# A change to a kernel

A Trainium2 kernel in raw Bass. Each change is traced through the code before it is run; then its result is given, and at the end why.

## The inputs

From the reference program:

~~~python
kernel_name = 'mk_flamingo_gated_d1_seqx_r4_4faa87'
~~~

The reference program's inputs, by name, type and shape:

~~~text
x: float32 [8, 512, 256]
ctx_1024: float32 [8, 512, 256]
g_xattn: float32 [1]
g_ffn: float32 [1]
L0_xattn_wq: float32 [256, 256]
L0_xattn_bq: float32 [256]
L0_xattn_wk: float32 [256, 256]
L0_xattn_bk: float32 [256]
L0_xattn_wv: float32 [256, 256]
L0_xattn_bv: float32 [256]
L0_xattn_wo: float32 [256, 256]
L0_xattn_bo: float32 [256]
L0_xattn_pos_bias: float32 [512, 512]
L0_xattn_gamma: float32 [256]
L0_xattn_beta: float32 [256]
L0_xattn_w1: float32 [256, 1024]
L0_xattn_b1: float32 [1024]
L0_xattn_w2: float32 [1024, 256]
L0_xattn_b2: float32 [256]
L0_ffn_W_r: float32 [256, 256]
L0_ffn_W_k: float32 [256, 256]
L0_ffn_W_v: float32 [256, 256]
L0_ffn_mu_r: float32 [256]
L0_ffn_mu_k: float32 [256]
~~~

## The kernel

This version passes the check below. Parts that the changes do not touch are left out, as marked.

~~~python
from contextlib import ExitStack
import concourse.bass as bass
from concourse import mybir
F32 = mybir.dt.float32
F32R = mybir.dt.float32r
ALU = mybir.AluOpType
ACT = mybir.ActivationFunctionType
AX_X = mybir.AxisListType.X
P = 128
BATCH = 8
T = 512
D = 256
# ... lines 13 to 15 left out
TT = T // P
DC = D // P
# ... lines 18 to 22 left out
FAR = 64 + TT
# ... lines 24 to 32 left out
def flamingo_gated_block(nc, A_x, A_ctx, A_vec, A_rows, A_far, A_pos, A_wk, A_wq, A_wv, A_wo,
                         A_w1, A_w2, A_fk, A_fr, A_fv, out):
    ctx = ExitStack()
    with ctx:
        def sb(name, cols, dt=F32):
            return ctx.enter_context(nc.sbuf_tensor(name, [P, cols], dt))[:, :]
        def sem(name):
            return ctx.enter_context(nc.semaphore(name))
        ident = sb("ident", P)
# ... lines 42 to 44 left out
        gamma_t = sb("gamma_t", D)
        beta_t = sb("beta_t", D)
        bo_rows = sb("bo_rows", D)
        gamma_rows = sb("gamma_rows", D)
        bias_rows = sb("bias_rows", D)
        minus_half, minus_one, eps_col = sb("minus_half", TT), sb("minus_one", TT), sb("eps_col", TT)
        unit_cols = [PAIR] * (NU - 1) + [DC * D]
# ... lines 52 to 55 left out
        far_in = sb("far_in", 2 * TT * FAR)
        tile_rows = sb("tile_rows", TT * FAR, F32R)
        far_c = sb("far_c", T, F32R)
        c_col = sb("c_col", TT)
        sums, sums_r = sb("sums", D), sb("sums_r", D, F32R)
        ek_sums = sb("ek_sums", DC * TT)
        ek_rows = sb("ek_rows", DC * 96)
        pos_nmax = sb("pos_nmax", TT)
        emb = [sb(f"emb{p}", TT * D) for p in range(2)]
        norm = sb("norm", TT * D)
# ... lines 66 to 69 left out
        ek_hi, ek_lo = sb("ek_hi", TT * D, F32R), sb("ek_lo", TT * D, F32R)
        y_hi, y_lo = ek_hi, ek_lo
        ev_hi, ev_lo = sb("ev_hi", TT * D, F32R), sb("ev_lo", TT * D, F32R)
        sq_hi, sq_lo = ev_hi, ev_lo
        res = sb("res", TT * D)
        val = res
        a_t = sb("a_t", DC * T)
        a_rows = [sb(f"a_rows{p}", TT * D) for p in range(2)]
# ... lines 78 to 81 left out
        x_beta = sb("x_beta", TT * D)
        x1 = sb("x1", TT * D)
        xn_t = sb("xn_t", DC * (T + 1))
        x_in = sb("x_in", TT * D)
# ... lines 86 to 89 left out
        out_sb = sb("out_sb", TT * D)
        stage = [hid[0], hid[1], x1, out_sb]
        UNIT_STAGE = [0, 1, 0, 1, 2, 3, 2, 3]
        KINDS = ("head", "mid", "ff", "fin")
# ... lines 94 to 101 left out
        ps = ctx.enter_context(nc.psum_tensor("ps", [P, 4 * PAIR], F32))
        def bank(pair, b=0, n=512):
            o = pair * PAIR + 512 * b
            return ps[:, o:o + n]
        def pair(k):
            return ps[:, k * PAIR:(k + 1) * PAIR]
        x_landed, ctx_landed, again_landed, out_stored = (sem("x_landed"), sem("ctx_landed"), sem("again_landed"),
                                                             sem("out_stored"))
        vec_landed, rows_landed, far_landed = sem("vec_landed"), sem("rows_landed"), sem("far_landed")
        tile_rows_done, c_col_done, far_masked, far_turned = (sem("tile_rows_done"), sem("c_col_done"),
                                                              sem("far_masked"), sem("far_turned"))
        far_hi_done, far_lo_done = sem("far_hi_done"), sem("far_lo_done")
        ek_summed, ek_rows_done = sem("ek_summed"), sem("ek_rows_done")
        sums_done, sums_kept, sums_hi_done, sums_lo_done = (sem("sums_done"), sem("sums_kept"), sem("sums_hi_done"),
                                                            sem("sums_lo_done"))
        unit_landed = [sem(f"unit_landed{u}") for u in range(NU)]
        pos_landed = [sem(f"pos_landed{u}") for u in range(2)]
        ident_set, const_set, dve_const, act_const = sem("ident_set"), sem("const_set"), sem("dve_const"), sem("act_const")
        w_hi_done, w_lo_done = sem("w_hi_done"), sem("w_lo_done")
        pos_masked, pos_max_done, pos_exp_done = sem("pos_masked"), sem("pos_max_done"), sem("pos_exp_done")
        pos_turned, ew_hi_done, ew_lo_done = sem("pos_turned"), sem("ew_hi_done"), sem("ew_lo_done")
        st_done = {k: sem(f"st_{k}_done") for k in KINDS}
        mv_done = {k: sem(f"mv_{k}_done") for k in KINDS}
        ve_done = {k: sem(f"ve_{k}_done") for k in KINDS}
        rs_done = {k: sem(f"rs_{k}_done") for k in KINDS}
        nmr_done = {k: sem(f"nmr_{k}_done") for k in KINDS}
        norm_done = {k: sem(f"norm_{k}_done") for k in ("head", "mid", "fin")}
        emb_bo_done, ff_sum_done = sem("emb_bo_done"), sem("ff_sum_done")
        a_scaled_done, a_rows_done = sem("a_scaled_done"), sem("a_rows_done")
        emb_done, emb_turned, emb_hi_done, emb_lo_done = (sem("emb_done"), sem("emb_turned"), sem("emb_hi_done"),
                                                          sem("emb_lo_done"))
        k_done, kmax_done, kshift_done, kbias_done = sem("k_done"), sem("kmax_done"), sem("kshift_done"), sem("kbias_done")
        ek_done, v_done, q_done, val_done, tanh_q_done, gate_q_done = (sem("ek_done"), sem("v_done"), sem("q_done"),
                                                                     sem("val_done"), sem("tanh_q_done"), sem("gate_q_done"))
        ek_turned, ek_hi_done, ek_lo_done = sem("ek_turned"), sem("ek_hi_done"), sem("ek_lo_done")
        ev_done, ev_hi_done, ev_lo_done = sem("ev_done"), sem("ev_hi_done"), sem("ev_lo_done")
# ... lines 138 to 144 stand in the diff
        hid_hi_done, hid_lo_done, w2_done, ff_half_done = (sem("hid_hi_done"), sem("hid_lo_done"), sem("w2_done"),
                                                           sem("ff_half_done"))
        x_beta_done, scaled_done, x1_done = sem("x_beta_done"), sem("scaled_done"), sem("x1_done")
        fin_turned, xn_t_done, delta_done = sem("fin_turned"), sem("xn_t_done"), sem("delta_done")
        xk_done, xr_done = sem("xk_done"), sem("xr_done")
        xk_hi_done, xk_lo_done, xr_hi_done, xr_lo_done = (sem("xk_hi_done"), sem("xk_lo_done"), sem("xr_hi_done"),
                                                              sem("xr_lo_done"))
        fk_done, fr_done, fv_done = sem("fk_done"), sem("fr_done"), sem("fv_done")
        relu_k_done, sq_done, sq_hi_done, sq_lo_done, tanh_r_done = (sem("relu_k_done"), sem("sq_done"), sem("sq_hi_done"),
                                                                   sem("sq_lo_done"), sem("tanh_r_done"))
        gated_done, out_done = sem("gated_done"), sem("out_done")
        def after(eng, s, count):
            if not isinstance(count, int) or count > 0:
                eng.wait_ge(s, count)
        def most(count, top):
            return min(count, top) if isinstance(count, int) else count
        def has(n):
            return not isinstance(n, int) or 0 <= n < BATCH
        def f32(ap):
            return ap.bitcast(F32)
        def tile(ap, a, n=D):
            return ap[:, a * n:(a + 1) * n]
        def low(eng, dst, src, hi, ready, count, done):
            eng.wait_ge(ready, count)
            eng.tensor_tensor(dst, src, f32(hi), ALU.subtract).then_inc(done, 1)
# ... lines 170 to 179 left out
        def make_emb(eng, n, p):
            eng.wait_ge(ctx_landed, 16 * (n + 1))
            eng.wait_ge(norm_done["head"], TT * (n + 1))
            eng.tensor_tensor(emb[p], norm, emb[p], ALU.add).then_inc(emb_done, 1)
        def is_last(n):
            return isinstance(n, int) and n == BATCH - 1
        def delta_buf(n):
            return x_beta if is_last(n) else out_sb
        def delta_of(eng, n, chunks=range(DC)):
# ... lines 189 to 192 left out
            for c in chunks:
                o = c * (T + 1)
                eng.wait_ge(xn_t_done, DC * n + c + 1)
                eng.tensor_tensor(tile(delta_buf(n), c, T), xn_t[:, o + 1:o + 1 + T], xn_t[:, o:o + T],
                                  ALU.subtract).then_inc(delta_done, 1)
# ... lines 198 to 203 left out
        def x1_of(n):
            return emb[BATCH % 2] if is_last(n) else x1
# ... lines 206 to 213 left out
        def ew_window(j):
            return bank(2 + j // 2, j % 2)[:, window(j):window(j) + WIN]
        HP = [0, 2, 0, 1]
# ... lines 217 to 220 left out
        def load_unit(eng, u):
            dst = stage[UNIT_STAGE[u]]
# ... lines 223 to 235 left out
        def _(sp):
            def batch_dma(sb_tile, dram, n):
                return sb_tile.rearrange("p (b a d) -> p b a d", b=1, a=TT), rows_of(dram, n)
            def load_x(n):
                if has(n - 4) and not (isinstance(n, int) and n < 4):
                    sp.wait_ge(sq_lo_done, n - 3)
                after(sp, norm_done["head"], TT * n)
                sp.dma_start(*batch_dma(x_in, A_x, n)).then_inc(x_landed, 16)
            def load_ctx(n, p):
                after(sp, res_done, n - 1)
                after(sp, emb_done, n)
                sp.dma_start(*batch_dma(emb[p], A_ctx, n)).then_inc(ctx_landed, 16)
# ... lines 248 to 257 left out
            sp.dma_start(far_in, A_far).then_inc(far_landed, 16)
            for k, row in ((2, bo_rows), (0, gamma_t), (0, gamma_rows), (1, beta_t), (3, bias_rows)):
                sp.dma_start(row, A_rows[:, k * D:(k + 1) * D]).then_inc(rows_landed, 16)
# ... lines 261 to 268 left out
            def step(i, p):
# ... lines 270 to 274 left out
                if isinstance(i, int) and i == 0:
# ... lines 276 to 289 left out
        def _(pool):
            def stats(kind, n):
# ... lines 292 to 294 left out
                pool.tensor_tensor(ve[kind], mvs[:, 1], eps_col, ALU.add).then_inc(ve_done[kind], 1)
# ... lines 296 to 299 left out
                else:
                    after(pool, norm_done[kind], TT * n)
# ... lines 302 to 304 left out
            def with_row(dst, src, row, op, done):
                r = row.rearrange("p (o d) -> p o d", o=1).to_broadcast([P, TT, D])
                pool.tensor_tensor(dst.rearrange("p (a d) -> p a d", a=TT), src.rearrange("p (a d) -> p a d", a=TT), r, op
                                   ).then_inc(done, 1)
            def add_row(ap, row, done):
                with_row(ap, ap, row, ALU.add, done)
            def scale_a(n, p):
                pool.wait_ge(norm_done["mid"], TT * (n + 1))
                after(pool, ff_sum_done, DC * (n - 1))
                with_row(a_rows[p], norm, gamma_rows, ALU.mult, a_scaled_done)
# ... lines 315 to 317 left out
            def emb_plus_bo(n, p):
                pool.wait_ge(emb_turned, n + 1)
                pool.wait_ge(rows_landed, 16 * 5)
                add_row(emb[p], bo_rows, emb_bo_done)
# ... lines 322 to 327 left out
            pool.memset(ident, 0.0).then_inc(ident_set, 1)
            pool.wait_ge(ident_set, 1)
            pool.affine_select(out=ident, in_=ident, compare_op=ALU.not_equal, fill=1.0, base=0,
# ... lines 331 to 335 left out
            stats("head", 0)
            for u in range(2):
                v = stage[2 + u].rearrange("p (a j) -> p a j", a=2)
                pool.wait_ge(pos_landed[u], 16)
                pool.affine_select(out=v, in_=v, compare_op=ALU.is_gt, fill=0.0, base=BAND + 2 * u * P,
                                   pattern=[[P, 2], [-1, T]], channel_multiplier=1).then_inc(pos_masked, 1)
                pool.wait_ge(pos_masked, 2 * u + 1)
                pool.affine_select(out=v, in_=v, compare_op=ALU.is_gt, fill=0.0, base=BAND - 2 * u * P,
                                   pattern=[[-P, 2], [1, T]], channel_multiplier=-1).then_inc(pos_masked, 1)
            emb_plus_bo(0, 0)
            stats("head", 1)
            make_emb(pool, 1, 1)
            def step(i, p):
# ... lines 349 to 359 left out
                if not (isinstance(i, int) and i == 0):
# ... lines 361 to 370 left out
                if has(e):
                    stats("head", e)
                if has(b):
                    stats("ff", b)
                if has(e):
                    make_emb(pool, e, p)
# ... lines 377 to 391 left out
        def _(dve):
# ... lines 393 to 396 left out
                if between is not None:
                    between()
                dve.wait_ge(st_done[kind], TT * (n + 1))
                after(dve, ve_done[kind], 2 * n)
                if kind == "ff":
                    after(dve, scaled_done, TT * n)
                dve.memset(held, 0.0)
                for a in range(TT):
                    dve.bn_aggr(tile(mv[kind], a, 2), tile(st[kind], a, HD)).then_inc(mv_done[kind], 1)
            def head_stats(n):
                dve.wait_ge(x_landed, 16 * (n + 1))
                row_stats("head", n, x_in)
            def emb_low(n):
                dve.wait_ge(emb_hi_done, n + 1)
                dve.tensor_tensor(emb_lo, pair(0), f32(emb_hi), ALU.subtract).then_inc(emb_lo_done, 1)
            def key_max(n, src=1):
                dve.wait_ge(k_done, n + 1)
                after(dve, kshift_done, n)
                dve.tensor_reduce(kmax, pair(src).rearrange("p (c t) -> p c t", c=DC), AX_X, ALU.max).then_inc(kmax_done, 1)
                dve.wait_ge(kmax_done, n + 1)
                after(dve, kbias_done, n)
                dve.tensor_tensor(kshift, kmax, vec[:, C_BK:C_BK + DC], ALU.add).then_inc(kshift_done, 1)
# ... lines 419 to 424 stand in the diff
                after(dve, norm_done["mid"], TT * n)
                dve.tensor_copy(val, pair(src)).then_inc(val_done, 1)
            def sum_keys(n):
                after(dve, ek_rows_done, n)
                for c in range(DC):
                    dve.wait_ge(ek_done, DC * n + c + 1)
                    dve.tensor_reduce(tile(ek_sums, c, TT), tile(ek_t, c, T).rearrange("p (j t) -> p j t", j=TT), AX_X,
                                      ALU.add).then_inc(ek_summed, 1)
                dve.wait_ge(ek_summed, DC * (n + 1))
                after(dve, sums_done, 2 * n)
# ... lines 435 to 443 stand in the diff
                dve.wait_ge(w_hi_done, u + 1)
                n = unit_cols[u]
                dve.tensor_tensor(w_lo[u][:, :n], stage[UNIT_STAGE[u]][:, :n], f32(w_hi[u])[:, :n],
                                  ALU.subtract).then_inc(w_lo_done, 1)
            def sums_low(n, part):
                dve.wait_ge(sums_hi_done, 2 * n + part + 1)
                src = sums if part == 1 else bank(2, 0, D)
                dve.tensor_tensor(sums_r[64:FAR], src[64:FAR], f32(sums_r)[64:FAR], ALU.subtract).then_inc(sums_lo_done, 1)
            def recip(n, c):
                dve.wait_ge(den_done, DC * n + c + 1)
                if c == 0:
                    dve.wait_ge(ek_turned, n + 1)
                dve.reciprocal(tile(y, c, T), bank(1, c)).then_inc(recip_done, 1)
            def make_y(n):
                for c in range(DC):
                    dve.wait_ge(num_done, DC * n + c + 1)
                    dve.wait_ge(recip_done, DC * n + c + 1)
                    dve.tensor_tensor(tile(y, c, T), bank(2, c), tile(y, c, T), ALU.mult).then_inc(ratio_done, 1)
                dve.wait_ge(gate_q_done, n + 1)
                for c in range(DC):
                    dve.wait_ge(ratio_done, DC * n + c + 1)
                    dve.scalar_tensor_tensor(out=tile(y, c, T), in0=tile(y, c, T), scalar=vec[:, C_BV + c:C_BV + c + 1],
                                             in1=tile(gate_q, c, T), op0=ALU.add, op1=ALU.mult).then_inc(y_done, 1)
            def scale_ff(n):
# ... lines 468 to 472 left out
                for a in range(TT):
                    dve.scalar_tensor_tensor(out=tile(x1_of(n), a), in0=tile(res, a), scalar=mv["ff"][:, 2 * a:2 * a + 1],
                                             in1=gamma_t, op0=ALU.subtract, op1=ALU.mult).then_inc(scaled_done, 1)
            def finish_x1(n):
                dve.wait_ge(rs_done["ff"], n + 1)
                dve.wait_ge(x_beta_done, n + 1)
                for a in range(TT):
                    dve.wait_ge(scaled_done, TT * n + a + 1)
                    dve.scalar_tensor_tensor(out=tile(x1_of(n), a), in0=tile(x1_of(n), a), scalar=rs["ff"][:, a:a + 1],
                                             in1=tile(x_beta, a), op0=ALU.mult, op1=ALU.add).then_inc(x1_done, 1)
            def ff_sum(n, p):
                after(dve, norm_done["mid"], most(TT * (n + 2), TT * BATCH))
                dve.wait_ge(a_rows_done, n + 1)
                for h in range(2):
                    dve.wait_ge(*((ff_half_done, n + 1) if h == 0 else (w2_done, NQ * (n + 1))))
                    dve.tensor_tensor(tile(res, h, 2 * D), bank(3, h), tile(a_rows[p], h, 2 * D), ALU.add
# ... lines 489 to 495 left out
            def normalise_tiles(kind, src, tiles):
                for a in tiles:
                    dve.tensor_scalar(tile(norm, a), tile(src, a), rs[kind][:, a:a + 1], nmr[kind][:, a:a + 1],
                                      ALU.mult, ALU.add).then_inc(norm_done[kind], 1)
            def normalise_fin(n):
                dve.wait_ge(mid_turned, most(n + 2, BATCH))
                dve.wait_ge(emb_done, most(n + 4, BATCH))
# ... lines 503 to 505 left out
            def mixed(n, dst, mu, done, chunks):
                for c in chunks:
                    dve.wait_ge(delta_done, DC * n + c + 1)
                    dve.scalar_tensor_tensor(out=tile(dst, c, T), in0=tile(delta_buf(n), c, T), scalar=vec[:, mu + c:mu + c + 1],
                                             in1=xn_t[:, c * (T + 1):c * (T + 1) + T], op0=ALU.mult, op1=ALU.add
                                             ).then_inc(done, 1)
            def mix_k(n, chunks=range(DC)):
                dve.wait_ge(norm_done["head"], most(TT * (n + 4), TT * BATCH))
# ... lines 514 to 519 left out
            def gate_ffn(n, parts=1, h=0):
                def part(ap):
# ... lines 522 to 524 left out
                dve.scalar_tensor_tensor(out=part(out_of(n)), in0=part(xr_of(n)), scalar=1.0, in1=part(pair(0)),
                                         op0=ALU.add, op1=ALU.mult).then_inc(gated_done, 1)
            def make_out(n, parts=1, h=0):
                def part(ap):
                    return tile(ap, h, PAIR // parts)
                dve.wait_ge(gated_done, n + h + 1)
                dve.scalar_tensor_tensor(out=part(out_of(n)), in0=part(out_of(n)), scalar=gates[:, 1:2],
                                         in1=part(x1_of(n)), op0=ALU.mult, op1=ALU.add).then_inc(out_done, 1)
            def attention_sum(n, p):
# ... lines 534 to 537 left out
                dve.tensor_tensor(res, pair(2), emb[p], ALU.add).then_inc(res_done, 1)
                dve.wait_ge(res_done, n + 1)
                row_stats("mid", n, res)
            def first_attention_sum():
                dve.wait_ge(emb_bo_done, 1)
                dve.wait_ge(ev_lo_done, 1)
                for h in range(2):
                    dve.wait_ge(*((wo_half_done, 1) if h == 0 else (wo_done, 1)))
                    dve.tensor_tensor(tile(res, h, 2 * D), bank(2, h), tile(emb[0], h, 2 * D), ALU.add
                                      ).then_inc(*((res_half_done, 1) if h == 0 else (res_done, 1)))
                    dve.wait_ge(*((res_half_done, 1) if h == 0 else (res_done, 1)))
                    for a in range(2 * h, 2 * h + 2):
                        dve.bn_stats(tile(st["mid"], a, HD), tile(res, a)).then_inc(st_done["mid"], 1)
                dve.wait_ge(st_done["mid"], TT)
                dve.memset(held, 0.0)
                for a in range(TT):
                    dve.bn_aggr(tile(mv["mid"], a, 2), tile(st["mid"], a, HD)).then_inc(mv_done["mid"], 1)
            def make_a(n):
                dve.wait_ge(mid_turned, n + 1)
                after(dve, a_hi_done, DC * n)
                after(dve, a_lo_done, n)
                for c in range(DC):
                    dve.tensor_scalar(tile(a_t, c, T), bank(2, c), vec[:, C_GAMMA + c:C_GAMMA + c + 1],
                                      vec[:, C_BETA + c:C_BETA + c + 1], ALU.mult, ALU.add).then_inc(a_done, 1)
            def a_low(n):
                dve.wait_ge(a_hi_done, DC * (n + 1))
                dve.tensor_tensor(a_lo, a_t, f32(a_hi), ALU.subtract).then_inc(a_lo_done, 1)
            def relu_half(n, q):
                j = NQ * n + q
                dve.wait_ge(w1_done, j + 1)
                after(dve, hid_lo_done, j - 1)
                dve.tensor_scalar(hid[q % 2][:, 0:512], bank(HP[q], 0), vec[:, C_B1 + 2 * q:C_B1 + 2 * q + 1], 0.0,
                                  ALU.add, ALU.max).then_inc(relu_dve_done, 1)
            dve.memset(ek_rows, 0.0).then_inc(const_set, 1)
            dve.memset(xn_t[:, 0:1], 0.0).then_inc(const_set, 1)
            dve.memset(xn_t[:, T + 1:T + 2], 0.0).then_inc(const_set, 1)
# ... lines 574 to 592 stand in the diff
                v = tile(far_in, TT + a, FAR)
                dve.tensor_scalar(v, v, c_col[:, a:a + 1], None, ALU.mult).then_inc(far_masked, 1)
            keep_values(0, 3)
            for j in range(TT):
# ... lines 597 to 605 stand in the diff
            dve.tensor_scalar(gamma_t, gamma_t, gates[:, 0:1], None, ALU.mult).then_inc(dve_const, 1)
            dve.wait_ge(dve_const, 2)
            dve.tensor_scalar(beta_t, beta_t, gates[:, 0:1], None, ALU.mult).then_inc(dve_const, 1)
            dve.tensor_scalar(gates[:, 1:2], gates[:, 2:3], 0.5, None, ALU.mult).then_inc(dve_const, 1)
            dve.wait_ge(dve_const, 4)
            def step(i, p):
                a, b, d, e = i - 2, i - 1, i + 1, i + 2
                first = isinstance(i, int) and i == 0
                sums_low(i, 0)
                recip(i, 0)
                if has(a):
                    mix_k(a, [0])
                sums_low(i, 1)
                if has(a):
                    mix_k(a, [1])
                if has(d):
                    emb_low(d)
                recip(i, 1)
                if has(a):
                    mix_r(a)
                make_y(i)
                if first:
                    unit_low(2)
# ... lines 629 to 631 left out
                if has(d) and not first:
                    key_max(d)
                if isinstance(i, int) and i == 1:
# ... lines 635 to 644 left out
                if first:
                    key_max(d, 3)
                    dve.wait_ge(emb_done, 2)
# ... lines 648 to 655 left out
                if has(e) and not first:
                    head_stats(e)
                if has(b):
                    ff_sum(b, 1 - p)
                make_a(i)
                if first:
                    head_stats(e)
                if has(b):
                    ff_stats(b, lambda: a_low(i))
                else:
                    a_low(i)
                if first:
                    unit_low(4)
                    unit_low(5)
                if has(b):
                    scale_ff(b)
                relu_half(i, 0)
                if first:
                    sum_keys(d)
                if has(b):
                    finish_x1(b)
                    fin_stats(b)
                relu_half(i, 1)
                if has(d):
                    keep_values(d)
# ... lines 681 to 687 stand in the diff
            delta_of(dve, a)
            mix_k(a)
            xk_low(dve, a)
            relu_half(b, 3)
            mix_r(a)
            dve.wait_ge(w2_done, NQ * b + 3)
            hidden_low(dve, b, 3)
            ff_sum(b, b % 2)
            ff_stats(b)
            scale_ff(b)
            finish_x1(b)
            fin_stats(b)
            sq_low(dve, a)
            normalise_fin(b)
            dve.wait_ge(sq_lo_done, a + 1)
            delta_of(dve, b)
            mix_k(b)
            mix_r(b, [0])
            xk_low(dve, b)
            mix_r(b, [1])
            gate_ffn(a)
            xr_low(dve, b)
# ... lines 710 to 716 left out
        def _(act):
            def normalise_tile(kind, src, a):
                act.activation(tile(norm, a), tile(src, a), ACT.Identity, bias=nmr[kind][:, a:a + 1],
                               scale=rs[kind][:, a:a + 1]).then_inc(norm_done[kind], 1)
            def normalise(kind, n, src):
                if kind == "head":
                    after(act, mid_turned, n - 1)
                    after(act, a_scaled_done, n - 1)
                    after(act, emb_done, n)
                elif kind == "mid":
                    after(act, fin_turned, DC * (n - 1))
                    after(act, emb_done, most(n + 2, BATCH))
                else:
                    act.wait_ge(mid_turned, most(n + 2, BATCH))
                    act.wait_ge(a_scaled_done, most(n + 2, BATCH))
                    act.wait_ge(emb_done, most(n + 4, BATCH))
                act.wait_ge(nmr_done[kind], n + 1)
                short = kind == "mid" and isinstance(n, int) and n == 0
                for a in range(FIN_DVE if kind == "fin" else 0, TT - FIRST_DVE if short else TT):
                    normalise_tile(kind, src, a)
            def unit_high(u):
                act.wait_ge(unit_landed[u], unit_count(u))
                n = unit_cols[u]
                act.activation(w_hi[u][:, :n], stage[UNIT_STAGE[u]][:, :n], ACT.Copy).then_inc(w_hi_done, 1)
            def emb_high(n):
                act.wait_ge(emb_turned, n + 1)
                act.activation(emb_hi, pair(0), ACT.Copy).then_inc(emb_hi_done, 1)
            def exp_keys(n, src=1):
                act.wait_ge(kbias_done, n + 1)
                after(act, y_lo_done, n)
                for c in range(DC):
                    act.activation(tile(ek_t, c, T), bank(src, c), ACT.Exp, bias=kbias[:, c:c + 1]).then_inc(ek_done, 1)
            def tanh_q(n, src=1):
                act.wait_ge(q_done, n + 1)
                after(act, y_done, DC * n)
                for c in range(DC):
                    act.activation(tile(gate_q, c, T), bank(src, c), ACT.Tanh, bias=half_bq[:, c:c + 1], scale=0.5
                                   ).then_inc(tanh_q_done, 1)
            def sigmoid_q(n):
                act.wait_ge(tanh_q_done, DC * (n + 1))
                act.activation(gate_q, gate_q, ACT.Copy, bias=0.5, scale=0.5).then_inc(gate_q_done, 1)
            def ek_high(n):
                act.wait_ge(ek_turned, n + 1)
                after(act, wo_done, n)
                act.activation(ek_hi, pair(0), ACT.Copy).then_inc(ek_hi_done, 1)
            def key_sums_high(n):
                act.wait_ge(sums_done, 2 * n + 1)
                after(act, num_done, DC * n)
                act.activation(sums_r[0:FAR], bank(2, 0, D)[0:FAR], ACT.Copy).then_inc(sums_hi_done, 1)
            def keep_sums(n):
                act.wait_ge(sums_done, 2 * n + 2)
                after(act, sums_lo_done, 2 * n)
                act.activation(sums[0:FAR], bank(2, 1, D)[0:FAR], ACT.Copy).then_inc(sums_kept, 1)
                act.wait_ge(den_done, DC * (n + 1))
                act.wait_ge(sums_kept, n + 1)
                act.activation(sums_r[0:FAR], sums[0:FAR], ACT.Copy).then_inc(sums_hi_done, 1)
            def ev_high(n):
                act.wait_ge(ev_done, n + 1)
                after(act, fv_done, n - 2)
                act.activation(ev_hi, val, ACT.Copy).then_inc(ev_hi_done, 1)
            def turned_copy(n):
                after(act, xr_done, DC * n)
                for c in range(DC):
                    o = c * (T + 1) + 1
                    act.wait_ge(fin_turned, DC * n + c + 1)
                    act.activation(xn_t[:, o:o + T], bank(2, c), ACT.Copy).then_inc(xn_t_done, 1)
            def mixed_high(n):
                for c in range(DC):
                    act.wait_ge(xk_done, DC * n + c + 1)
                    act.activation(tile(xk_hi, c, T), tile(xk, c, T), ACT.Copy).then_inc(xk_hi_done, 1)
            def mixed_r_high(n):
                act.wait_ge(xr_done, DC * (n + 1))
                act.activation(xr_hi, xr_of(n), ACT.Copy).then_inc(xr_hi_done, 1)
# ... lines 790 to 796 left out
            def square_high(n):
                act.wait_ge(sq_done, n + 1)
                act.wait_ge(num_done, most(DC * (n + 3), DC * BATCH))
                act.activation(sq_hi, xk, ACT.Copy).then_inc(sq_hi_done, 1)
            def y_high(n):
                act.wait_ge(y_done, DC * (n + 1))
                act.activation(y_hi, y, ACT.Copy).then_inc(y_hi_done, 1)
            def a_high(n):
                after(act, w1_done, NQ * n)
                for c in range(DC):
                    act.wait_ge(a_done, DC * n + c + 1)
                    act.activation(tile(a_hi, c, T), tile(a_t, c, T), ACT.Copy).then_inc(a_hi_done, 1)
            def relu_half(n, q):
# ... lines 810 to 812 left out
                act.activation(hid[q % 2][:, 512:PAIR], bank(HP[q], 1), ACT.Relu,
                               bias=vec[:, C_B1 + 2 * q + 1:C_B1 + 2 * q + 2]).then_inc(relu_act_done, 1)
            def hidden_high(n, q):
# ... lines 816 to 819 left out
                act.activation(hid_hi[q % 2], hid[q % 2], ACT.Copy).then_inc(hid_hi_done, 1)
            act.wait_ge(ident_set, 2)
            act.activation(c_col, ident[:, 0:TT], ACT.Tanh).then_inc(c_col_done, 1)
            act.wait_ge(x_landed, 16)
            for u in range(2):
                act.dma_start(stage[2 + u].rearrange("p (a j) -> p a j", a=2),
                              A_pos.rearrange("(a p) j -> p a j", p=P)[:, 2 * u:2 * u + 2]).then_inc(pos_landed[u], 16)
            load_unit(act, 1)
            act.wait_ge(nmr_done["head"], 1)
            for a in range(TT - FIRST_DVE):
                normalise_tile("head", x_in, a)
            unit_high(0)
            emb_high(0)
            act.wait_ge(vec_landed, 16)
            act.activation(half_bq, vec[:, C_BQ:C_BQ + DC], ACT.Copy, scale=0.5).then_inc(act_const, 1)
            act.activation(gates[:, 0:1], vec[:, C_GX:C_GX + 1], ACT.Tanh).then_inc(act_const, 1)
            act.activation(gates[:, 2:3], vec[:, C_GF:C_GF + 1], ACT.Tanh).then_inc(act_const, 1)
            unit_high(1)
            act.wait_ge(far_landed, 16)
            act.activation(tile_rows, far_in[:, 0:TT * FAR], ACT.Copy).then_inc(tile_rows_done, 1)
            for u in range(2):
                act.wait_ge(pos_max_done, u + 1)
                for a in range(2):
                    v = tile(stage[2 + u], a, T)
                    act.activation(v, v, ACT.Exp, bias=pos_nmax[:, 2 * u + a:2 * u + a + 1]).then_inc(pos_exp_done, 1)
                if u == 0:
                    unit_high(2)
                    exp_keys(0)
            act.wait_ge(c_col_done, 1)
            act.activation(c_col, pos_nmax, ACT.Exp).then_inc(c_col_done, 1)
            act.wait_ge(act_const, 1)
            tanh_q(0, 2)
            ek_high(0)
            for j in range(TT):
# ... lines 854 to 860 stand in the diff
            sigmoid_q(0)
            unit_high(3)
            def step(i, p):
                a, b, d, e = i - 2, i - 1, i + 1, i + 2
                first = isinstance(i, int) and i == 0
                if first:
                    unit_high(4)
                if has(b):
                    hidden_high(b, 1)
                if has(d):
                    after(act, v_done, d)
                    emb_high(d)
                keep_sums(i)
                if isinstance(i, int) and i == 1:
                    unit_high(6)
                    unit_high(7)
                if has(a):
                    mixed_high(a)
                if first:
                    unit_high(5)
                if has(a):
                    mixed_r_high(a)
                    relu_k(a)
# ... lines 884 to 901 left out
                if has(e):
                    normalise("head", e, x_in)
# ... lines 904 to 941 left out
        def _(pe):
            def mm(o, s, m, start, stop):
                return pe.matmul(o, s, m, start=start, stop=stop, skip_group_check=True)
            def turn(dst, src, done, by_chunk=False):
                for c in range(DC):
                    for a in range(TT):
                        last = pe.transpose(bank(dst, c)[:, a * P:(a + 1) * P],
                                            src[:, D * a + c * P:D * a + (c + 1) * P], ident)
                    if by_chunk or c == DC - 1:
                        last.then_inc(done, 1)
            def turn_back(dst, src, done):
                for a in range(TT):
                    for c in range(DC):
                        last = pe.transpose(tile(pair(dst), a)[:, c * P:(c + 1) * P],
                                            src[:, T * c + a * P:T * c + (a + 1) * P], ident)
                last.then_inc(done, 1)
            def unit(u, k):
                return w_hi[u][:, 512 * k:512 * (k + 1)], w_lo[u][:, 512 * k:512 * (k + 1)]
            def channels_out(dst, w, act_hi, act_lo, lo_ready, lo_count, done, hi_ready=None, hi_count=0):
                hi, lo = w
                for k in range(DC):
                    if hi_ready is not None:
                        pe.wait_ge(hi_ready, hi_count + k + 1)
                    for c in range(DC):
                        for r in (hi, lo):
                            mm(bank(dst, c), r[:, D * k + c * P:D * k + (c + 1) * P], tile(act_hi, k, T),
                               k == 0 and r is hi, False)
                pe.wait_ge(lo_ready, lo_count)
                for c in range(DC):
                    for k in range(DC):
                        last = mm(bank(dst, c), hi[:, D * k + c * P:D * k + (c + 1) * P], tile(act_lo, k, T),
                                  False, k == DC - 1)
                last.then_inc(done, 1)
            def rows_out(dst, w, act_hi, act_lo, lo_ready, lo_count, done, half_done=None, between=None):
# ... lines 976 to 983 left out
                def low_part(tiles):
                    for a in tiles:
                        o = tile(pair(dst), a)
                        for k in range(DC):
                            s = act_lo[:, T * k + a * P:T * k + (a + 1) * P]
                            last = mm(o, s, tile(hi, k), False, a % 2 == 1 and k == DC - 1)
                    return last
# ... lines 991 to 1005 left out
            def turn_emb(n, p):
                pe.wait_ge(emb_done, n + 1)
                after(pe, ev_done, n)
                turn(0, emb[p], emb_turned)
# ... lines 1010 to 1029 left out
            def near(dst, c, part, ew, first=False):
                for j in range(TT):
                    o = bank(dst, c)[:, window(j):window(j) + WIN]
                    for w in ew:
                        mm(o, part[:, D * j + c * P:D * j + (c + 1) * P], tile(w, j, WIN),
                           first and j == 0 and w is ew[0], False)
            def weigh(n, part, dst, hi, lo, lo_ready, done):
                near(dst, 0, hi, (ew_hi, ew_lo), True)
                if part == 0:
                    pe.wait_ge(lo_ready, n + 1)
                    near(dst, 0, lo, (ew_hi,))
                    after(pe, xn_t_done, DC * (n - 1))
                    relus_read(NQ * (n - 1) + 2)
                    pe.wait_ge(ek_rows_done, n + 1)
                    for c in range(DC):
                        last = pe.transpose(bank(2, 0)[0:FAR, c * P:(c + 1) * P], ek_rows[:, 96 * c:96 * c + FAR], ident)
                else:
                    o = bank(2, 1, D)[0:FAR]
                    for p in (hi, lo):
                        if p is lo:
                            pe.wait_ge(lo_ready, n + 1)
                        for j in range(TT):
                            last = mm(o, tile(tile_rows, j, FAR), tile(p, j), p is hi and j == 0, p is lo and j == TT - 1)
                last.then_inc(sums_done, 1)
# ... lines 1054 to 1059 stand in the diff
                pe.wait_ge(sums_lo_done, 2 * n + part + 1)
                for c in range(DC):
                    mm(bank(dst, c), sums_r[0:FAR, c * P:(c + 1) * P], far_c[0:FAR], False, True).then_inc(done, 1)
            def hidden(n, q, hi_count=None):
                for k in range(DC):
                    if hi_count is not None:
                        pe.wait_ge(a_hi_done, hi_count + k + 1)
                    for b in range(2):
                        m = 2 * q + b
                        for w in (w_hi, w_lo):
                            mm(bank(HP[q], b), w[2 + k][:, m * P:(m + 1) * P], tile(a_hi, k, T), k == 0 and w is w_hi, False)
                pe.wait_ge(a_lo_done, n + 1)
                for b in range(2):
                    m = 2 * q + b
                    for k in range(DC):
                        last = mm(bank(HP[q], b), w_hi[2 + k][:, m * P:(m + 1) * P], tile(a_lo, k, T), False, k == DC - 1)
                last.then_inc(w1_done, 1)
            def add_hidden(n, q):
                r = q % 2
                def add(part, act_part, a, last_part):
                    for b in range(2):
                        m = 2 * q + b
                        s = act_part[:, T * b + a * P:T * b + (a + 1) * P]
                        for w in part:
                            o = mm(tile(pair(3), a), s, tile(w[4 + m // 4], m % 4),
                                   q == 0 and a % 2 == 0 and b == 0 and part is hi_lo and w is w_hi,
                                   last_part and q == NQ - 1 and a % 2 == 1 and b == 1)
# ... lines 1087 to 1091 left out
                for a in range(TT):
                    add(hi_lo, hid_hi[r], a, False)
                pe.wait_ge(hid_lo_done, NQ * n + q + 1)
                for a in range(TT):
                    last = add(hi_only, hid_lo[r], a, True)
                    if q == NQ - 1 and a == TT // 2 - 1:
                        last.then_inc(ff_half_done, 1)
                last.then_inc(w2_done, 1)
            def turn_fin(n):
                pe.wait_ge(norm_done["fin"], TT * (n + 1))
                relus_read(most(NQ * (n + 1) + 2, NQ * BATCH))
                turn(2, norm, fin_turned, by_chunk=True)
            def ffn_k(n):
                pe.wait_ge(emb_lo_done, most(n + 4, BATCH))
                channels_out(key_pair(n), unit(6, 0), xk_hi, xk_lo, xk_lo_done, n + 1, fk_done, xk_hi_done, DC * n)
            def ffn_r(n):
                pe.wait_ge(ratio_done, most(DC * (n + 3), DC * BATCH))
                pe.wait_ge(xn_t_done, DC * (n + 1))
                pe.wait_ge(xr_hi_done, n + 1)
                rows_out(2, unit(6, 1), xr_hi, xr_lo, xr_lo_done, n + 1, fr_done)
            def ffn_v(n, between=None):
                pe.wait_ge(sq_hi_done, n + 1)
                relus_read(most(NQ * (n + 1) + 3, NQ * BATCH))
# ... lines 1115 to 1121 stand in the diff
            pe.wait_ge(w_lo_done, 2)
            values(0, 3)
            pe.wait_ge(ek_done, DC)
            turn_keys(0)
            pe.wait_ge(pos_exp_done, TT)
            for u in range(2):
                pe.wait_ge(*((tanh_q_done, DC) if u == 0 else (val_done, 1)))
                for b in range(2):
                    for a in range(TT):
                        j = 2 * u + b
                        last = pe.transpose(bank(2 + u, b)[:, a * P:(a + 1) * P],
                                            stage[2 + a // 2][:, T * (a % 2) + j * P:T * (a % 2) + (j + 1) * P], ident)
# ... lines 1134 to 1140 stand in the diff
                first = isinstance(i, int) and i == 0
                pe.wait_ge(ek_hi_done, i + 1)
# ... lines 1143 to 1150 stand in the diff
                pe.wait_ge(ev_hi_done, i + 1)
                pe.wait_ge(sums_lo_done, 2 * i + 1)
                weigh(i, 1, 2, ev_hi, ev_lo, ev_lo_done, num_done)
                if has(b):
                    add_hidden(b, 1)
                if has(a):
                    if isinstance(a, int) and a == 0:
                        pe.wait_ge(w_lo_done, NU)
                    ffn_k(a)
                if first:
                    keys(d, 3)
                    queries(d, keys_in=3)
                elif has(d):
                    keys(d)
                if has(a):
                    ffn_r(a)
                if has(b):
                    if has(a):
                        pe.wait_ge(sq_done, a + 1)
                    pe.wait_ge(emb_lo_done, most(b + 3, BATCH))
                    hidden(b, 2)
                if has(a):
                    pe.wait_ge(tanh_r_done, a + 1)
# ... lines 1174 to 1186 left out
                pe.wait_ge(norm_done["mid"], TT * (i + 1))
                turn(2, norm, mid_turned)
# ... lines 1189 to 1230 left out
_SHAPE = (BATCH, T, D)
def kernel(x, ctx_1024, g_xattn, g_ffn, L0_xattn_wq, L0_xattn_bq, L0_xattn_wk, L0_xattn_bk, L0_xattn_wv, L0_xattn_bv,
# ... lines 1233 to 1242 left out
    rows = np.broadcast_to(np.concatenate([np.asarray(v) for v in (L0_xattn_gamma, L0_xattn_beta, L0_xattn_bo, L0_xattn_b2)])[None, :],
                           (P, 4 * D))
    far = np.zeros((P, 2, TT, FAR), np.float32)
# ... lines 1246 to 1265 left out
~~~

## The check

Each version is built for the chip and then run in the instruction-level simulator with its race detector on. The run must end, and the outputs must be finite and agree with the reference within bounds. A version can fail by a data race, a semaphore race, a deadlock, NaN or inf, wrong values, a read of memory that it has not written, or a refusal by the build. The simulator fills memory that was never written with NaN and refuses most reads of bytes that still belong to an earlier tile.

## Change 1, to the kernel above

~~~diff
--- before.py
+++ after.py
@@ -138,7 +138,7 @@
         den_done, num_done, recip_done, ratio_done = sem("den_done"), sem("num_done"), sem("recip_done"), sem("ratio_done")
         y_done, y_hi_done, y_lo_done = sem("y_done"), sem("y_hi_done"), sem("y_lo_done")
         wo_half_done, fv_half_done = sem("wo_half_done"), sem("fv_half_done")
-        res_half_done = sem("res_half_done")
+        res_half_done, emb_half_done = sem("res_half_done"), sem("emb_half_done")
         wo_done, res_done, mid_turned = sem("wo_done"), sem("res_done"), sem("mid_turned")
         a_done, a_hi_done, a_lo_done = sem("a_done"), sem("a_hi_done"), sem("a_lo_done")
         w1_done, relu_dve_done, relu_act_done = sem("w1_done"), sem("relu_dve_done"), sem("relu_act_done")
@@ -419,6 +419,10 @@
                 dve.wait_ge(kshift_done, n + 1)
                 after(dve, ek_done, DC * n)
                 dve.tensor_tensor(kbias, vec[:, C_BK:C_BK + DC], kshift, ALU.subtract).then_inc(kbias_done, 1)
+            def pos_max(u):
+                dve.wait_ge(pos_masked, 2 * u + 2)
+                dve.tensor_reduce(pos_nmax[:, 2 * u:2 * u + 2], stage[2 + u].rearrange("p (a j) -> p a j", a=2), AX_X,
+                                  ALU.max, negate=True).then_inc(pos_max_done, 1)
             def keep_values(n, src=1):
                 dve.wait_ge(v_done, n + 1)
                 after(dve, scaled_done, TT * (n - 1))
@@ -435,9 +439,10 @@
                 dve.tensor_copy(ek_rows.rearrange("p (c k r) -> p c k r", c=DC, k=3)[:, :, :, 0:TT],
                                 ek_sums.rearrange("p (c k j) -> p c k j", c=DC, k=1).to_broadcast([P, DC, 3, TT])
                                 ).then_inc(ek_rows_done, 1)
-            def key_parts(n):
+            def keys_low(n):
                 dve.wait_ge(ek_hi_done, n + 1)
                 dve.tensor_tensor(ek_lo, pair(0), f32(ek_hi), ALU.subtract).then_inc(ek_lo_done, 1)
+            def weigh_values(n):
                 dve.wait_ge(val_done, n + 1)
                 dve.tensor_tensor(val, pair(0), val, ALU.mult).then_inc(ev_done, 1)
             def unit_low(u):
@@ -574,19 +579,21 @@
             head_stats(0)
             dve.wait_ge(nmr_done["head"], 1)
             normalise_tiles("head", x_in, range(TT - FIRST_DVE, TT))
-            make_emb(dve, 0, 0)
+            dve.wait_ge(ctx_landed, 16)
+            dve.wait_ge(norm_done["head"], TT)
+            for h in range(2):
+                v = tile(emb[0], h, 2 * D)
+                dve.tensor_tensor(v, tile(norm, h, 2 * D), v, ALU.add
+                                  ).then_inc(*((emb_half_done, 1) if h == 0 else (emb_done, 1)))
             unit_low(0)
+            pos_max(0)
             emb_low(0)
             unit_low(1)
-            for u in range(2):
-                dve.wait_ge(pos_masked, 2 * u + 2)
-                dve.tensor_reduce(pos_nmax[:, 2 * u:2 * u + 2], stage[2 + u].rearrange("p (a j) -> p a j", a=2), AX_X,
-                                  ALU.max, negate=True).then_inc(pos_max_done, 1)
-                if u == 0:
-                    head_stats(1)
-                    key_max(0)
+            key_max(0)
+            pos_max(1)
             dve.wait_ge(const_set, 3)
             sum_keys(0)
+            head_stats(1)
             dve.wait_ge(far_landed, 16)
             dve.wait_ge(c_col_done, 2)
             for a in range(TT):
@@ -597,9 +604,10 @@
                 dve.wait_ge(ew_hi_done, j + 1)
                 dve.tensor_tensor(tile(ew_lo, j, WIN), ew_window(j), f32(tile(ew_hi, j, WIN)), ALU.subtract
                                   ).then_inc(ew_lo_done, 1)
+            keys_low(0)
             dve.wait_ge(far_hi_done, 1)
-            dve.tensor_tensor(far_c[32:64], bank(1)[32:64], f32(far_c)[32:64], ALU.subtract).then_inc(far_lo_done, 1)
-            key_parts(0)
+            dve.tensor_tensor(far_c[32:64], bank(1, 1)[32:64], f32(far_c)[32:64], ALU.subtract).then_inc(far_lo_done, 1)
+            weigh_values(0)
             dve.wait_ge(act_const, 3)
             dve.wait_ge(rows_landed, 16 * 5)
             dve.tensor_tensor(bias_rows, bias_rows, beta_t, ALU.add).then_inc(dve_const, 1)
@@ -681,7 +689,8 @@
                 if has(b):
                     normalise_fin(b)
                 if has(d):
-                    key_parts(d)
+                    keys_low(d)
+                    weigh_values(d)
             run_steps(dve, step)
             a, b = BATCH - 2, BATCH - 1
             relu_half(b, 2)
@@ -854,7 +863,7 @@
                 act.wait_ge(pos_turned, j // 2 + 1)
                 act.activation(tile(ew_hi, j, WIN), ew_window(j), ACT.Copy).then_inc(ew_hi_done, 1)
             act.wait_ge(far_turned, 1)
-            act.activation(far_c[0:FAR], bank(1)[0:FAR], ACT.Copy).then_inc(far_hi_done, 1)
+            act.activation(far_c[0:FAR], bank(1, 1)[0:FAR], ACT.Copy).then_inc(far_hi_done, 1)
             normalise("head", 1, x_in)
             key_sums_high(0)
             ev_high(0)
@@ -1054,6 +1063,9 @@
                 if part == 1:
                     near(dst, 0, lo, (ew_hi,))
                     pe.wait_ge(sums_kept, n + 1)
+                if isinstance(n, int) and n == 0 and part == 0:
+                    pe.wait_ge(tile_rows_done, 1)
+                    pe.wait_ge(far_lo_done, 1)
                 near(dst, 1, hi, (ew_hi, ew_lo), True)
                 near(dst, 1, lo, (ew_hi,))
                 pe.wait_ge(sums_hi_done, 2 * n + part + 1)
@@ -1115,7 +1127,13 @@
                 rows_out(0, unit(7, 0), sq_hi, sq_lo, sq_lo_done, n + 1, fv_done,
                          fv_half_done if isinstance(n, int) and n >= BATCH - 2 else None, between)
             pe.wait_ge(ident_set, 2)
-            turn_emb(0, 0)
+            for h in range(2):
+                pe.wait_ge(*((emb_half_done, 1) if h == 0 else (emb_done, 1)))
+                for c in range(DC):
+                    for a in range(2 * h, 2 * h + 2):
+                        last = pe.transpose(bank(0, c)[:, a * P:(a + 1) * P],
+                                            emb[0][:, D * a + c * P:D * a + (c + 1) * P], ident)
+            last.then_inc(emb_turned, 1)
             pe.wait_ge(w_lo_done, 1)
             keys(0)
             queries(0, 2)
@@ -1134,7 +1152,7 @@
                 last.then_inc(pos_turned, 1)
             pe.wait_ge(far_masked, TT)
             for a in range(TT):
-                last = pe.transpose(bank(1)[0:FAR, a * P:(a + 1) * P], tile(far_in, TT + a, FAR), ident)
+                last = pe.transpose(bank(1, 1)[0:FAR, a * P:(a + 1) * P], tile(far_in, TT + a, FAR), ident)
             last.then_inc(far_turned, 1)
             def step(i, p):
                 a, b, d = i - 2, i - 1, i + 1
@@ -1143,8 +1161,6 @@
                 pe.wait_ge(val_done, i + 1)
                 if first:
                     pe.wait_ge(ew_lo_done, TT)
-                    pe.wait_ge(tile_rows_done, 1)
-                    pe.wait_ge(far_lo_done, 1)
                 weigh(i, 0, 1, ek_hi, ek_lo, ek_lo_done, den_done)
                 if has(d):
                     turn_emb(d, 1 - p)
~~~

### Trace

1. The hunks in order.
- Semaphores: `emb_half_done` is added.
- DVE: a helper `pos_max(u)` holds the reduce over `stage[2 + u]` into `pos_nmax`.
- DVE: `key_parts` is split into `keys_low` (pair 0 into `ek_lo`) and `weigh_values` (pair 0 times `val`).
- DVE prologue: the first embedding is made in halves of 512 columns. `pos_max(0)` moves before `emb_low(0)`, `pos_max(1)` after `key_max(0)`, and `head_stats(1)` after `sum_keys(0)`.
- DVE: `keys_low(0)` moves before the far subtract, which now reads `bank(1, 1)`; `weigh_values(0)` comes after it.
- DVE step: the two calls are adjacent.
- ACT: the far copy reads `bank(1, 1)`.
- PE `weigh`: for n = 0, part 0, waits on `tile_rows_done` and `far_lo_done` stand before the chunk-1 `near`.
- PE prologue: the first turn of the embedding is in halves.
- PE: the far transposes write `bank(1, 1)`, and the two waits leave `step`.

2. Semaphore supply. The Trainium skill's overview gives the 256 hardware semaphores on the core, of which some are reserved. The printed declarations come to roughly 140 (20 of them from the five KINDS dictionaries, 8 from `unit_landed`), so one more fits.

3. First embedding on DVE. `make_emb(dve, 0, 0)` waited for `ctx_landed` 16 and `norm_done["head"]` 4, and the inline code waits for the same. Half 0 writes emb[0] columns 0:512 and increments `emb_half_done` to 1. Half 1 writes 512:1024 and increments `emb_done` to 1. Together they cover TT*D = 1024 columns, and the in-place operand is the same view for input and output.

4. Does any reader on `emb_done` 1 touch half 0 without order? PE takes tiles a = 0, 1 after `emb_half_done` 1 and a = 2, 3 after `emb_done` 1. With D = 256 the tile offsets are 0, 256 and 512, 768, so each read lies in its own half. PE reading half 0 while DVE writes half 1 touches disjoint columns. Pool's `emb_plus_bo(0, 0)` rewrites emb[0] after `emb_turned` 1, which comes from the final transpose (c = 1, a = 3). The tensor page states that matmuls finish in program order, so all eight have read by then.

5. `norm` is overwritten by ACT's `normalise("head", 1, x_in)`, which waits for `emb_done` 1, the second half only. Is the first half's read of `norm` covered? ACT also waits for `nmr_done["head"]` 2. Pool produces that in `stats("head", 1)`, after `emb_plus_bo(0, 0)` waited for `emb_turned`, and PE raised that only after its wait on `emb_half_done` 1. The chain of semaphores covers half 0 without relying on DVE queue order.

6. Transposes into bank(0, 0) and bank(0, 1). The order is c=0 a=0,1; c=1 a=0,1; c=0 a=2,3; c=1 a=2,3. Columns `a * P` for a = 0..3 fill 512 per bank. A later transpose may clear written bits in the bank, but the PSUM page says data is not cleared and nothing here accumulates. ACT's `emb_high(0)` and DVE's `emb_low(0)` read pair 0 only after `emb_turned`, so PE does not share the bank with a reader.

7. `pos_max(0)` before `emb_low(0)`: can this close a cycle? It waits for `pos_masked` 2. Pool raises that after `stats("head", 0)`, fed by DVE's earlier `head_stats(0)`, and after `pos_landed[0]` 16. ACT issues that DMA behind `x_landed` 16 and `ident_set` 2. None of these needs `emb_low(0)`. ACT's `unit_high(0)` and `emb_high(0)` do not wait for it either.

8. `key_max(0)` then `pos_max(1)`. `key_max(0)` needs `k_done` 1, from PE `keys(0)` on emb_hi, emb_lo and `w_lo_done` 1; `unit_low(0)` and `emb_low(0)` stand before it. ACT at u = 0 waits for `pos_max_done` 1 (already raised), then `exp_keys(0)` waits for `kbias_done` 1 from `key_max(0)`. At u = 1 ACT waits for `pos_max_done` 2, from `pos_max(1)`, which stands behind `key_max(0)` and itself waits for Pool's `pos_masked` 4. Pool reaches 4 before `emb_plus_bo`. The in-place exponentials on stage[3] follow the reduce, and the later Exp of `pos_nmax` into `c_col` follows count 2.

9. `head_stats(1)` after `sum_keys(0)`. `sum_keys(0)` waits for `ek_done` 1 and 2, which ACT raises in its u = 0 trip. `head_stats(1)` then waits for `x_landed` 32; `load_x(1)` waits for `norm_done["head"]` 4. Users of the statistics are Pool `stats("head", 1)`, Pool `make_emb(1, 1)` and ACT `normalise("head", 1)`. ACT reaches the last only after exponentials, `ek_high(0)`, the window copies and the far copy. The far copy needs `far_turned`, hence `far_masked`, hence `c_col_done` 2, and all of those come from ACT instructions placed before the normalise. DVE's far mask stands after `head_stats(1)` and needs nothing from Pool's second statistics. No cycle closes. The head of `row_stats` is left out, but its count for n = 1 is unchanged.

10. The far block in bank(1, 1). Its former contents are chunk 1 of the keys. Readers are `key_max(0)` on DVE (finished before `kbias_done`) and `exp_keys(0)` on ACT. PE passes `ek_done` 2 before `turn_keys(0)`, so both are over before the four transposes. These write partitions 0:68 over 4 x 128 = 512 columns. ACT copies exactly that range and DVE subtracts partitions 32:64 after `far_hi_done` 1. All three sites changed to `bank(1, 1)`; none still names bank(1, 0).

11. Removed step waits. PE now begins `near(1, 0, hi, ...)` with only `ew_lo_done` 4, `ek_hi_done` 1 and `val_done` 1. This writes bank(1, 0), while ACT and DVE may still be reading bank(1, 1). The PSUM page says different banks do not collide. Readers of bank(1, 0) were the key readers closed in step 10. Next, the `ek_rows` transposes write bank(2, 0): windows there were read by ACT and DVE before `ew_lo_done` 4.

12. First write to bank(1, 1) by `near(1, 1, ..., True)`: it stands after `pe.wait_ge(far_lo_done, 1)`. DVE raised that after its own read and after `far_hi_done`, so ACT's read is covered too. PE first reads `far_c` in the final matmuls, later still. `tile_rows` is first read in part 1, after the moved wait. The condition `n == 0 and part == 0` holds for `weigh(i, 0, 1, ...)` whenever `first` held, since i is the integer 0 there.

13. Is there a deadlock with PE paused inside `weigh(0, 0)` for `far_lo_done`? Beforehand it waits for `ek_lo_done` 1 and `ek_rows_done` 1. DVE's order is `ew_lo` x4, `keys_low(0)`, far subtract. `keys_low(0)` waits for `ek_hi_done` 1, which ACT raises before its window copies. The far subtract needs ACT's far copy, which needs `far_turned`, issued before the step. `sums_done` 1 is raised by PE before the new waits, and ACT's `key_sums_high(0)` and DVE's `sums_low(0, 0)` come later on their queues. All are met.

14. The `key_parts` split. `keys_low` reads pair 0 and writes `ek_lo`; `weigh_values` reads pair 0 and `val`, with `val_done` from `keep_values(0, 3)` above it. PE overwrites pair 0 only in `turn_emb(1, ...)` after `ev_done` 1, and `ev_done` is raised behind both DVE reads; PE also waited for `ek_lo_done` directly. In the steps the two calls give the old sequence for every d, middle and last alike.

15. Weighing. No access lost its ordering, every wait has a producer ahead of it, and all new operands keep legal partitions and one PSUM input. The riskiest new access is the early `near` on pair 1 while bank(1, 1) still holds the far block. It is closed by `pe.wait_ge(far_lo_done, 1)` before chunk 1. The forecast is a pass, with the left-out wait lines as the remaining doubt.

Verdict before the run: it passes the check (chance of passing: 92 in 100).

### Result

The version passed the check.

## Why change 1 passed

A near version failed with a data race:

~~~text
PsumBankConflict: PSUM bank conflict (core 0): PE WRITE(ps) and the earlier Activation READ(ps) both use PSUM bank 2, partitions 0-31, and nothing orders them: the earlier instruction is Activation instruction #30 and engine PE is only synchronized with Activation instructions through #29.
Prior Instruction I-1911 : ACT Activation wait:S[far_turned]>=1 out=[dt.float32r@far_c_set:[[512, 68], [1, 512]]] in=[dt.float32@ps_set+1024:[[4096, 68], [1, 512]], 0, 1, 0] func=ActivationFunctionType.Copy  update:S[far_hi_done]++1
[cut]
~~~

From that version to this one:

~~~diff
--- before.py
+++ after.py
@@ -607,5 +607,5 @@
             keys_low(0)
             dve.wait_ge(far_hi_done, 1)
-            dve.tensor_tensor(far_c[32:64], bank(1)[32:64], f32(far_c)[32:64], ALU.subtract).then_inc(far_lo_done, 1)
+            dve.tensor_tensor(far_c[32:64], bank(1, 1)[32:64], f32(far_c)[32:64], ALU.subtract).then_inc(far_lo_done, 1)
             weigh_values(0)
             dve.wait_ge(act_const, 3)
@@ -864,5 +864,5 @@
                 act.activation(tile(ew_hi, j, WIN), ew_window(j), ACT.Copy).then_inc(ew_hi_done, 1)
             act.wait_ge(far_turned, 1)
-            act.activation(far_c[0:FAR], bank(1)[0:FAR], ACT.Copy).then_inc(far_hi_done, 1)
+            act.activation(far_c[0:FAR], bank(1, 1)[0:FAR], ACT.Copy).then_inc(far_hi_done, 1)
             normalise("head", 1, x_in)
             key_sums_high(0)
@@ -1064,11 +1064,11 @@
                     near(dst, 0, lo, (ew_hi,))
                     pe.wait_ge(sums_kept, n + 1)
+                if isinstance(n, int) and n == 0 and part == 0:
+                    pe.wait_ge(tile_rows_done, 1)
+                    pe.wait_ge(far_lo_done, 1)
                 near(dst, 1, hi, (ew_hi, ew_lo), True)
                 near(dst, 1, lo, (ew_hi,))
                 pe.wait_ge(sums_hi_done, 2 * n + part + 1)
                 pe.wait_ge(sums_lo_done, 2 * n + part + 1)
-                if isinstance(n, int) and n == 0 and part == 0:
-                    pe.wait_ge(tile_rows_done, 1)
-                    pe.wait_ge(far_lo_done, 1)
                 for c in range(DC):
                     mm(bank(dst, c), sums_r[0:FAR, c * P:(c + 1) * P], far_c[0:FAR], False, True).then_inc(done, 1)
@@ -1153,5 +1153,5 @@
             pe.wait_ge(far_masked, TT)
             for a in range(TT):
-                last = pe.transpose(bank(1)[0:FAR, a * P:(a + 1) * P], tile(far_in, TT + a, FAR), ident)
+                last = pe.transpose(bank(1, 1)[0:FAR, a * P:(a + 1) * P], tile(far_in, TT + a, FAR), ident)
             last.then_inc(far_turned, 1)
             def step(i, p):
~~~

The easiest place to break was the far block, parked in pair 1, which `weigh(0, 0)` then uses as its output. The change drops `pe.wait_ge(far_lo_done, 1)` from the start of `step`. Nothing then orders PE's first write, `near(dst, 0, hi, (ew_hi, ew_lo), True)`, after ACT's far copy.

The near version kept the block in `bank(1)`, the bank of chunk 0. Its message names PE's write against ACT's read of `ps_set+1024`, 68 partitions by 512 columns, in PSUM bank 2, which is `bank(1, 0)`. PE was synchronized with ACT only through #29, and the copy is #30. The message does not print the PE instruction; chunk 0's `near` is the likely one.

Here the transposes, the ACT copy and the DVE subtract all use `bank(1, 1)`, so chunk 0 meets no far reader. `pe.wait_ge(far_lo_done, 1)` now stands before `near(dst, 1, hi, (ew_hi, ew_lo), True)`, the first chunk-1 write. DVE raises that semaphore on its subtract, after waiting for `far_hi_done`, so it covers both readers.

The rule is that two engines on one bank and quadrant must be ordered. It comes from the PSUM page and the message. Moving the block without moving the wait was not run.

On a chip. No chip run of this version is shown, and a pass in the simulator leaves that open.

The trace in hindsight. Steps 10 to 12 decided it: one bank at all three sites, chunk 0 free to start, chunk 1 behind `far_lo_done`.

Step 9 is false in "all of those come from ACT instructions": `far_turned` comes from PE's transposes and `far_masked` from DVE's `tensor_scalar`; of the three, ACT raises `c_col_done`. The absence of a cycle still holds.

Step 14 is false in "PE overwrites pair 0 only in `turn_emb(1, ...)`": `HP = [0, 2, 0, 1]` also sends `hidden` q = 0 and 2 to `bank(0, ...)`, and `ffn_v` calls `rows_out(0, ...)`.

Step 9 left the omitted head of `row_stats` open. The pass shows that the reordered `head_stats(1)` causes no deadlock or reported race in the simulator.

To carry over. When a wait is moved later past PE writes, list the bank and quadrant each skipped write targets, and check that every other engine's pending read or write uses a different bank or quadrant or is ordered before that write, and that no skipped instruction reads what the wait guards.
